# A change to a kernel

A Trainium2 kernel in raw Bass. Each change is traced through the code before it is run; then its result is given, and at the end why.

## The inputs

From the reference program:

~~~python
kernel_name = 'mk_adj_resnorm_d4_adj_r2_c8e243'
~~~

The reference program's inputs, by name, type and shape:

~~~text
x: float32 [4096, 64]
adj: float32 [4096, 4096]
L0_gnn_W: float32 [64, 64]
L0_gnn_b: float32 [64]
L1_gnn_W: float32 [64, 128]
L2_gnn_W: float32 [64, 64]
L2_gnn_Theta: float32 [64, 64]
L2_gnn_Wq: float32 [64, 64]
L2_gnn_bq: float32 [64]
L2_gnn_Wv: float32 [64, 64]
L2_gnn_bv: float32 [64]
L3_gnn_weight: float32 [64, 64]
L3_gnn_bias: float32 [64]
~~~

## The kernel

This version passes the check below. Parts that the changes do not touch are left out, as marked.

~~~python
import concourse.bass as bass
from concourse import mybir
from contextlib import ExitStack, contextmanager
import numpy as np
F32 = mybir.dt.float32
BF16 = mybir.dt.bfloat16
I32 = mybir.dt.int32
I16 = mybir.dt.int16
ALU = mybir.AluOpType
ACT = mybir.ActivationFunctionType
AX = mybir.AxisListType
P = 128
N = 4096
F = 64
NB = N // P
# ... lines 16 to 26 left out
ONE_EXPONENT_B = 2 ** 7
THETAS = [0.000244 + (1.0 - float(np.exp(-0.1 * it))) * (0.0003 - 0.000244) for it in range(2)]
class Step:
    def __init__(self, n, k, it, unroll, seq):
        self.n, self.k, self.it, self.unroll, self.seq = n, k, it, unroll, seq
        self.block = seq[n] if it is None else n + (seq[k] - k)
    def back(self, by):
        return Step(self.n - by, self.k - by, self.it, self.unroll, self.seq)
    def turn(self, slots, resident=0):
        before = len([m for m in range(resident, self.k) if (self.k - m) % slots == 0])
        return before if self.it is None else self.it * (self.unroll // slots) + before
def row_blocks(e, unroll, lead, body, seq=range(32)):
    groups = (NB - lead) // unroll
    assert lead + groups * unroll == NB
    assert len({seq[n] - n for n in range(lead, NB)}) == 1
    for n in range(lead):
        body(Step(n, n, None, unroll, seq))
    with e.Fori(0, groups) as it:
        for u in range(unroll):
            body(Step(it * unroll + (lead + u), lead + u, it, unroll, seq))
def last_step(n, seq=range(32)):
    return Step(n, n, None, 1, seq)
def wait(e, sem, value):
    if isinstance(value, int) and value <= 0:
        return
    e.wait_ge(sem, value)
def build(nc, d):
    ctx = ExitStack()
    with ctx:
        def sb(name, shape, dt=F32):
            return ctx.enter_context(nc.sbuf_tensor(name, shape, dt))
        ps = ctx.enter_context(nc.psum_tensor("ps", [P, 8, BANK], F32))
        res = sb("res", [P, NB, F])
        moved_block = sb("moved_block", [P, N])[:, :]
        moved = moved_block[:, 0:HALF].rearrange("p (n f) -> p n f", f=F)
        curT = moved_block[:, HALF:N]
        xw = sb("xw", [P, NB, F])
        spare = sb("spare", [P, 2, NB, F])
        cur = spare[:, 0, :, :]
        tmp = spare[:, 1, :, :]
        spare_block = spare[:, :, :, :].rearrange("p s n f -> p (s n f)")
        accT = sb("accT", [P, HALF])
        rows = sb("rows", [P, 2 * BANK])
        edgeT = sb("edgeT", [P, HALF])
        q2 = sb("query_twice", [P, N])
        x2 = sb("node_twice", [P, N])
        tally = edgeT[:, :].bitcast(BF16)
        stage = sb("stage", [P, 8, F])
        ident = sb("ident", [P, P])
        centre_w = sb("centre_w", [P, P])
        ident_b = sb("ident_b", [P, P], BF16)
        comp_b = sb("comp_b", [P, NB], BF16)
        ones = sb("ones", [P, 1])
        zeros_b = sb("zeros_b", [P, BANK], BF16)
        after_b = sb("after_b", [P, P], BF16)
        neg_ident_b = sb("neg_ident_b", [P, P], BF16)
        start_bias = sb("start_bias", [P, 1])
        less_one_exponent = sb("less_one_exponent", [P, 1])
        twice = sb("twice", [P, 7, P])
        w0, w1s, w1n, wq, wv, w2, w3 = (twice[:, i, :] for i in range(7))
        theta = sb("theta", [P, F])
        bv = sb("bv", [P, F])
        bq8 = sb("bq8", [P, 1])
        b0 = sb("b0", [P, 1])
        b3 = sb("b3", [P, 1])
        st = {n: sb(n, [P, NB]) for n in ("mean", "var", "std", "rdeg", "struct", "norm", "rnorm", "comp", "feat",
                                          "dv", "score", "node")}
        st["conn"], st["refuse"] = st["rdeg"], st["std"]
# ... lines 95 to 105 stand in the diff
        agg = [xw[:, 16 * s:16 * s + 16, :] for s in range(2)]
        stream = sb("stream", [P, 6, N])
        slot = [*(stream[:, s, :] for s in range(6)), q2[:, :], x2[:, :]]
        Hp = nc.dram_tensor("pruned", (NB, P, N), F32, kind="Internal").ap()
        starts_kept = nc.dram_tensor("row_starts", (P, N), BF16, kind="Internal").ap()
        def by_rows(m):
            return m.rearrange("(n p) c -> n p c", p=P)
        adj_b, adjT_b = by_rows(d["adj"]), by_rows(d["adjT"])
        @contextmanager
        def phase(name, ahead=()):
            made = list(ahead)
            def sem(n):
                s = nc.alloc_semaphore(f"{name}_{n}")
                made.append(s)
                return s
            with nc.Block() as block:
                yield block, sem
            nc.clear_and_free_semaphores(made)
            nc.all_engine_barrier()
        def loads_ahead(name):
            return [nc.alloc_semaphore(f"{name}_row_block_loaded{s}") for s in range(8)]
        nat4 = ps[:, 0:4, :].rearrange("p b (k f) -> p (b k) f", f=F)
        nat4b = ps[:, 4:8, :].rearrange("p b (k f) -> p (b k) f", f=F)
        fold4 = ps[:, 0:4, :].rearrange("p b c -> p (b c)")
        fold4b = ps[:, 4:8, :].rearrange("p b c -> p (b c)")
        def per_node(a):
            return a[:, :].unsqueeze(2).to_broadcast([P, NB, F])
        def per_node_part(a, k):
            return part(a, k).unsqueeze(2).to_broadcast([P, QB, F])
        def per_feature(a, blocks=NB):
            return a[:, :].unsqueeze(1).to_broadcast([P, blocks, F])
        def even_odd(a):
            return a.rearrange("p (c h q) -> p h c q", h=2, q=P)
# ... lines 139 to 161 left out
        def rows_to_columns(bank, before=lambda half: None):
# ... lines 163 to 272 left out
        def edge_products(sem, src, v_done, with_starts=False):
# ... lines 274 to 342 left out
            def make_starts(half):
                def make(act):
                    act.wait_ge(starts_counted, half + 1)
                    for c in range(4):
                        nc.scalar.activation(bank_of(tally, 4 * half + c).bitcast(I16), ps[:, c, :], ACT.Relu,
                                             bias=start_bias[:, :], scale=-float(ONE_EXPONENT_B))\
# ... lines 349 to 356 left out
        def edge_pass(block, sem, src, begun):
# ... lines 358 to 378 left out
            loaded = [*begun]
            places = (2, 3, 7, 6, 0, 1, 4, 5)
# ... lines 381 to 385 left out
            def _(sp):
                for n in range(8, NB):
                    sp.wait_ge(used, tenant(n)[-1] + 1)
                    sp.dma_start(slot[places[place(n)]], adj_b[n]).then_inc(loaded[place(n)], 16)
# ... lines 390 to 393 left out
            def _(pe):
# ... lines 395 to 397 left out
                for n in range(NB):
                    pe.wait_ge(loaded[place(n)], 16 * (len(tenant(n)) + 1))
                    if n % 8 == 0:
                        pe.wait_ge(v_taken, n // 8 + 1)
                    edge_block(n, slot[places[place(n)]]).then_inc(used, 1)
# ... lines 403 to 420 left out
        def two_halves(s):
            return slot[s].rearrange("p (n c) -> p n c", n=2)
# ... lines 423 to 446 left out
        SLOTS = 8
# ... lines 448 to 478 left out
        with phase("front") as (block, sem):
# ... lines 480 to 485 left out
            loaded = [sem(f"tile_loaded{s}") for s in range(SLOTS)]
# ... lines 487 to 517 left out
            def first_arrival(m):
                return loaded[m % SLOTS], 16 * (m // SLOTS + 1)
            def second_arrival(t):
                return loaded[t % SLOTS], 16 * (2 * TILES // SLOTS + t // SLOTS)
            def edge_arrival(n):
                return loaded[edge_place(n)], 16 * (4 * TILES // SLOTS - 1 + len(edge_tenant(n)) + 1)
            @block.sync
            def _(sp):
# ... lines 526 to 530 left out
                for m in range(2 * TILES):
# ... lines 532 to 534 left out
                    sp.dma_start(two_halves(m % SLOTS), pair_half(*first_tile(m))).then_inc(loaded[m % SLOTS], 16)
                for t in range(RESIDENT, 2 * TILES):
                    sp.wait_ge(used, 2 * TILES + t - SLOTS + 1)
                    sp.wait_ge(added, added_second[t - SLOTS])
                    sp.dma_start(two_halves(t % SLOTS), pair_half(*second_tile(t))).then_inc(loaded[t % SLOTS], 16)
                for n in range(NB):
# ... lines 541 to 545 left out
                    sp.dma_start(slot[edge_place(n)], adj_b[n]).then_inc(loaded[edge_place(n)], 16)
# ... lines 547 to 563 left out
            def _(pe):
# ... lines 565 to 573 left out
                def column_sums(src, half):
                    for e in range(2):
                        for c in range(4):
                            last = nc.tensor.matmul(ps[32 * c:32 * c + 1, 4 + half, :], ones[:, :],
# ... lines 578 to 657 left out
                for n in range(NB):
# ... lines 659 to 661 left out
                    edge_block(n, slot[edge_place(n)]).then_inc(used, 1)
# ... lines 663 to 697 left out
            def _(dve):
# ... lines 699 to 702 left out
                do(v.memset(ones[:, :], 1.0))
# ... lines 704 to 718 left out
                def count_tile(src, half, done, first):
                    counts = tally[:, HALF * half:HALF * half + HALF]
                    for e in range(2):
                        wait(dve, added, done - 2 + e)
# ... lines 723 to 755 left out
                for m in range(2 * TILES):
# ... lines 757 to 761 left out
                    else:
                        wait(dve, added, added_first[m] - 1)
                        if half in copied:
                            step = v.tensor_tensor(spare_block, slot[m % SLOTS], spare_block, ALU.add)
                        else:
# ... lines 767 to 769 left out
                            step = v.tensor_copy(spare_block, slot[m % SLOTS])
# ... lines 771 to 826 left out
        def global_softmax_scalar(act, sems):
            act.wait_ge(sems["bias_ready"], 1)
            nc.scalar.activation(st["score"][:, :], st["score"][:, :], ACT.Exp, bias=gl["gneg"][:, :],
                                 accum_out=gl["gsum"][:, :]).then_inc(sems["part_sum"], 1)
        starts = moved[:, :, :].rearrange("p n f -> p (n f)").bitcast(BF16)
        def half_blocks(m):
            half, k = divmod(m, HB)
            pair = adjT_b[NB - 2 - 2 * k:NB - 2 * k]
            return pair.rearrange("n p c -> p n c")[:, :, HALF * half:HALF * half + HALF]
        def two_half_blocks(s):
            return slot[(2, 3, 7, 0, 1, 4)[s]].rearrange("p (n c) -> p n c", n=2)
        SOFT = ("part_max", "all_max", "bias_ready", "part_sum", "all_sum")
        SL3 = 3
        CHUNK = 2 * BANK
        NC = N // CHUNK
        held = [*(stream[:, s, :] for s in range(3)), spare_block, moved_block]
        prod = [stream[:, 3 + s, :] for s in range(3)]
        def score_products(pe, t, scores_ready, chunk_used, stationary, operands):
            for c in range(NC):
                if t.n == 0:
                    pe.wait_ge(*operands[c])
                slot = (NC * t.k + c) % SL3
                wait(pe, chunk_used, t.n * NC + (c - 2))
                rows_n = slice(P * t.block, P * t.block + P)
                for h in range(2):
                    last = nc.tensor.matmul(ps[:, 2 * slot + h, :], stationary[F * h:F * h + F, rows_n],
                                            bank_of(edgeT[F * h:F * h + F, :], c), start=True, stop=True)
                last.then_inc(scores_ready, 1)
        def column_sums_begin():
            for half in range(2):
                nc.tensor.matmul(ps[:, 6 + half, :], zeros_b[:, 0:P], zeros_b[:, :],
                                 start=True, stop=False, skip_group_check=True)
        def take_all_rows(copy, half):
            return copy(rows[:, BANK * half:BANK * half + BANK], ps[:, 6 + half, :])
        def add_column_sums(w, src):
            for half in range(2):
                for g in range(4):
# ... lines 864 to 871 stand in the diff
                    between()
                dve.wait_ge(scores_ready, t.n * NC + (c + 1))
# ... lines 874 to 889 stand in the diff
                sem(n) for n in ("last_fold_ready", "last_fold_taken", "support_ready", "support_taken"))
            chain = sem("last_step")
            decay_ready, cleaned, weighed, summed, sup_split = (
                sem(n) for n in ("decay_ready", "decay_cleaned", "edges_weighed", "unit_summed", "support_split"))
            acc_taken, out_made, out_stored = sem("acc_taken"), sem("out_made"), sem("out_stored")
            out_norm = LayerNorm(lambda n: sem("out_" + n))
            SL, QC = 6, 4
            units = 2 * NB
            loaded, starts_loaded = next_ahead[0:SL], next_ahead[SL]
            clean = q2[:, 0:HALF]
            weight = [q2[:, HALF:N].bitcast(BF16)[:, HALF * i:HALF * i + HALF] for i in range(2)]
            support = [stream[:, 5, :].bitcast(BF16)[:, HALF * i:HALF * i + HALF].rearrange("p (n f) -> p n f", f=F)
                       for i in range(3)]
            @block.sync
            def _(sp):
                for m in range(SL, NB):
                    sp.wait_ge(weighed, 2 * QC * (m - SL + 1))
                    sp.dma_start(two_half_blocks(m % SL), half_blocks(m)).then_inc(loaded[m % SL], 16)
                for k in range(4):
                    sp.wait_ge(out_made, k + 1)
                    sp.dma_start(part(d["out"], k), part(cur, k)).then_inc(out_stored, 16)
                sp.wait_ge(out_stored, 64)
            @block.scalar
            def _(act):
                def clean_unit(u):
                    for c in range(QC):
                        act.wait_ge(decay_ready, QC * u + c + 1)
                        nc.scalar.activation(bank_of(clean, c).bitcast(I32), ps[:, c, :].bitcast(I32), ACT.Relu,
                                             bias=less_one_exponent[:, :], scale=1.0).then_inc(cleaned, 1)
                def take_fold(j):
                    act.wait_ge(fold_ready, j + 1)
                    nc.scalar.copy(bank_of(curT, TURN[j]), ps[:, 4 + j, :]).then_inc(fold_taken, 1)
                def take_support(j):
# ... lines 923 to 944 left out
            def _(dve):
# ... lines 946 to 954 left out
                for u in range(units):
                    m = u // 2
                    if u % 2 == 0:
                        dve.wait_ge(loaded[m % SL], 16 * (m // SL + 1))
                    wait(dve, summed, u - 1)
# ... lines 960 to 974 left out
                dve.wait_ge(summed, units)
# ... lines 976 to 982 left out
            def _(pe):
                def begin(half):
                    for c in range(QC):
                        wait(pe, cleaned, half * QC * (NB - 1) + half * (c + 1))
# ... lines 987 to 1028 left out
                for u in range(units):
# ... lines 1030 to 1041 left out
                    last.then_inc(summed, 1)
                pe.wait_ge(acc_taken, 4)
                project(nat4, accT, centre_w, out_norm.centred)
        for it in range(2):
            th = THETAS[it]
            last_it = it == 1
            with phase(f"i{it}_attend") as (block, sem):
                HELD = 5
                loaded = [sem(f"block_loaded{s}") for s in range(HELD)]
                scores_ready, chunk_used, max_ready = sem("scores_ready"), sem("chunk_used"), sem("max_ready")
                seen = sem("scores_seen")
                exp_done, rz_ready, summed = sem("exp_done"), sem("rz_ready"), sem("block_summed")
                edge_low, edge_high = sem("edge_low_taken"), sem("edge_high_taken")
                seq = [*((28, 29, 26, 27) if last_it else (26, 27, 28, 29)), 30, 31, *range(26)]
                R, LEAD = 3, 8
# ... lines 1057 to 1059 left out
                        nc.vector.tensor_copy(bank_of(edgeT, k), bank_of(fold4b, k)).then_inc(edge_low, 1)
                @block.scalar
                def _(act):
                    for k in (2, 3):
                        nc.scalar.copy(bank_of(edgeT, k), bank_of(fold4b, k)).then_inc(edge_high, 1)
                @block.sync
                def _(sp):
                    for n in range(R, NB):
                        wait(sp, chunk_used, (n - (HELD - 1)) * NC)
                        sp.dma_start(held[n % HELD], adj_b[seq[n]]).then_inc(loaded[n % HELD], 16)
                @block.tensor
                def _(pe):
                    def column_sum(t):
                        s = t.k % SL3
                        pe.wait_ge(rz_ready, t.n + 1)
                        add_column_sums(rz[:, s:s + 1], prod[s]).then_inc(summed, 1)
                    def body(t):
                        score_products(pe, t, scores_ready, chunk_used, q2,
                                       ((edge_low, 1), (edge_low, 2), (edge_high, 1), (edge_high, 2)))
                        if t.n == 0:
                            column_sums_begin()
                        if t.n >= 2:
                            column_sum(t.back(2))
                    for n in range(NB):
                        body(last_step(n, seq))
                    column_sum(last_step(NB - 2, seq))
                    column_sum(last_step(NB - 1, seq))
                @block.vector
                def _(dve):
                    def reciprocal(t):
                        s = t.k % SL3
                        dve.wait_ge(exp_done, t.n + 1)
                        nc.vector.reciprocal(rz[:, s:s + 1], zsum[:, s:s + 1]).then_inc(rz_ready, 1)
                    def body(t):
# ... lines 1094 to 1107 stand in the diff
                comp_ready, mask_ready, masked = sem("comp_ready"), sem("mask_ready"), sem("nodes_masked")
                comp_sems = {n: sem("comp_" + n) for n in SOFT}
                @block.scalar
                def _(act):
                    take_all_rows(nc.scalar.copy, 1).then_inc(high_taken, 1)
                    global_softmax_scalar(act, comp_sems)
                @block.gpsimd
                def _(pool):
                    global_softmax_pool(pool, comp_sems)
                @block.tensor
                def _(pe):
                    rows_to_columns(0, lambda half: pe.wait_ge((rows_taken, high_taken)[half], 1))\
                        .then_inc(att_ready, 1)
                    pe.wait_ge(comp_ready, 1)
                    for c in range(HB):
                        for h in range(2):
                            b = 2 * c + h
                            last = nc.tensor.matmul(fold4b[F * h:F * h + F, P * c:P * c + P],
                                                    comp_b[:, b:b + 1].to_broadcast([P, F]), ident_b[:, :],
                                                    start=True, stop=True)
                        if c % 4 == 3:
                            last.then_inc(mask_ready, 1)
                @block.vector
                def _(dve):
                    v = nc.vector
                    do = Chain(dve, chain)
                    take_all_rows(v.tensor_copy, 0).then_inc(rows_taken, 1)
                    do(v.tensor_scalar(st["score"][:, :], st["struct"][:, :], 0.5, None, ALU.mult))
                    dve.wait_ge(att_ready, 1)
                    do(v.tensor_scalar(st["mean"][:, :], columns(0), 0.5 / N, None, ALU.mult))
                    do(v.tensor_tensor(st["score"][:, :], st["mean"][:, :], st["score"][:, :], ALU.add))
                    global_softmax_vector(dve, do, comp_sems)
                    do(v.tensor_scalar(st["comp"][:, :], st["score"][:, :], th, None, ALU.is_ge))
                    v.tensor_copy(comp_b[:, :], st["comp"][:, :]).then_inc(comp_ready, 1)
                    do(v.tensor_scalar(st["refuse"][:, :], st["comp"][:, :], -REFUSE, REFUSE, ALU.mult, ALU.add))
                    do(v.tensor_tensor(st["feat"][:, :], st["norm"][:, :], st["comp"][:, :], ALU.mult))
                    do(v.tensor_scalar(st["feat"][:, :], st["feat"][:, :], FEAT_FLOOR, None, ALU.max))
                    for k in range(4):
# ... lines 1146 to 1160 stand in the diff
                moved_ready, deg_floor, deg_root = sem("moved_ready"), sem("deg_floor"), sem("deg_root")
                node_chain = sem("node_step")
                node_sems = {n: sem("node_" + n) for n in SOFT}
                chunk_loaded = [sem(f"chunk_loaded{s}") for s in range(3)]
                gathered, turned, aggT_taken, agg_turned, agg_scaled, scattered = (
                    sem(n) for n in ("gathered", "turned", "gathered_taken", "aggregate_turned",
                                     "aggregate_scaled", "scattered"))
                msg_taken, out_ready, out_taken = sem("msg_taken"), sem("out_ready"), sem("out_taken")
                next_ahead = [sem(f"last_layer_loaded{s}") for s in range(7)] if last_it else loads_ahead(f"i{it + 1}_edge")
                norm = LayerNorm(sem) if last_it else None
                chunk_slot = [spare_block, slot[6], slot[7]]
                groups, CH = 8, 4
                by_place = accT[:, :].rearrange("p (m q r) -> p q m r", q=4, r=32)
                turned_pair = [stream[:, 2 * y:2 * y + 2, :].rearrange("p s n -> p (s n)") for y in range(3)]
                def first_row(c):
                    return (24 + 8 * c) % NB
# ... lines 1177 to 1183 stand in the diff
                        g, c = divmod(x, CH)
                        rows_c = slice(first_row(c), first_row(c) + 8)
                        sp.dma_start(chunk_slot[x % 3].rearrange("p (n j) -> p n j", n=8),
# ... lines 1187 to 1202 stand in the diff
                            load_chunk(0)
                        if n == 29:
                            wait_stored(19)
                            load_chunk(1)
                    wait_stored(27)
                    sp.wait_ge(scores_ready, NB * NC)
                    load_chunk(2)
                    wait_stored(NB)
                    for x in range(3, groups * CH):
                        sp.wait_ge(gathered, x - 2)
                        sp.wait_ge(turned, x - 2)
                        load_chunk(x)
                    if last_it:
                        sp.wait_ge(gathered, groups * CH)
                        sp.dma_start(starts, starts_kept).then_inc(next_ahead[6], 16)
                    if last_it:
                        sp.wait_ge(scattered, groups - 1)
                        for m in range(3):
                            if m == 2:
                                sp.wait_ge(turned, groups * CH - 2)
                            sp.dma_start(two_half_blocks(m), half_blocks(m)).then_inc(next_ahead[m], 16)
                        sp.wait_ge(scattered, groups)
                        for m in range(3, 6):
                            sp.dma_start(two_half_blocks(m), half_blocks(m)).then_inc(next_ahead[m], 16)
                    else:
                        sp.wait_ge(scattered, groups - 1)
                        for n, s in ((0, 2), (1, 3)):
                            sp.dma_start(slot[s], adj_b[n]).then_inc(next_ahead[n], 16)
                        for n, s, x in ((2, 7, groups * CH - 3), (3, 6, groups * CH - 1)):
                            assert chunk_slot[x % 3] is slot[s]
                            sp.wait_ge(gathered, x + 1)
                            sp.wait_ge(turned, x + 1)
                            sp.dma_start(slot[s], adj_b[n]).then_inc(next_ahead[n], 16)
                        sp.wait_ge(scattered, groups)
                        for n, s in ((4, 0), (5, 1), (6, 4), (7, 5)):
                            sp.dma_start(slot[s], adj_b[n]).then_inc(next_ahead[n], 16)
                @block.tensor
# ... lines 1240 to 1246 stand in the diff
                        if t.n == 0:
                            column_sums_begin()
                        if t.n >= 2:
                            column_sum(t.back(2))
                    for n in range(NB):
                        body(last_step(n, seq))
                    column_sum(last_step(NB - 2, seq))
                    column_sum(last_step(NB - 1, seq))
                    pe.wait_ge(chunk_used, NB * NC)
                    rows_to_columns(5, lambda half: pe.wait_ge(rows_ready, half + 1)).then_inc(deg_ready, 1)
                    def gather(x):
                        g, c = divmod(x, CH)
                        if g == 0:
                            pe.wait_ge(moved_ready, c + 1)
                        src = chunk_slot[x % 3].rearrange("p (n j) -> p n j", n=8)
                        pe.wait_ge(chunk_loaded[x % 3], 16 * (x // 3 + 1))
                        if c == 0:
                            wait(pe, aggT_taken, g - 1)
                        if x == CH:
                            pe.wait_ge(copies_taken, 1)
                        for k in range(8):
                            h = k % 2
                            last = nc.tensor.matmul(ps[F * h:F * h + F, 4 + g % 2, :],
                                                    natural_block(moved, first_row(c) + k), src[:, k, :],
                                                    start=c == 0 and k < 2, stop=c == CH - 1 and k >= 6,
                                                    skip_group_check=True)
                        last.then_inc(gathered, 1)
                    def aggregate(g):
                        pe.wait_ge(aggT_taken, g + 1)
                        wait(pe, agg_scaled, 16 * g)
                        for b in range(16):
                            for q in range(4):
                                last = nc.tensor.matmul(
# ... lines 1280 to 1286 left out
                            if b % 4 == 0:
                                pe.wait_ge(agg_scaled, 16 * g + b + 4)
                            for h in range(2):
                                src = turned_pair[(2 * g + h) % 3].rearrange("p (n b r) -> p n b r", n=16, r=32)
                                for q in range(4):
                                    r = slice(32 * q, 32 * q + 32)
                                    last = nc.tensor.matmul(ps[F * h:F * h + F, q, :], agg[g % 2][r, b, :],
                                                            src[r, :, b, :], start=g == 0 and b == 0,
                                                            stop=g == groups - 1 and b == 15, skip_group_check=True)
                        last.then_inc(scattered, 1)
                    for g in range(groups):
                        for c in range(CH):
                            gather(CH * g + c)
                            if c == 0 and g > 0:
                                scatter(g - 1)
                        if g == 0:
                            pe.wait_ge(inverse_ready, 1)
                            for q in range(4):
                                for o in range(4):
                                    last = nc.tensor.matmul(
                                        ps[32 * o:32 * o + 32, 5, P + NB * q:P + NB * q + NB],
                                        ident[:, 32 * q:32 * q + 32], st["var"][:, :], start=True, stop=True)
                            last.then_inc(copies_ready, 1)
                        aggregate(g)
                    scatter(groups - 1)
                    pe.wait_ge(msg_taken, 4)
                    for pair in ((24, 16), (0, 8)) if last_it else ((0, 8), (24, 16)):
                        for k in range(8):
                            for n in pair:
                                h, m = divmod(place(n + k), 16)
                                at = 8 * TURN.index(n // 8) + k if last_it else n + k
                                last = nc.tensor.matmul(nat4b[:, at, :], accT[F * h:F * h + F, P * m:P * m + P],
                                                        theta[F * h:F * h + F, :], start=True, stop=True)
# ... lines 1320 to 1353 stand in the diff
                    act.wait_ge(deg_floor, 1)
                    nc.scalar.activation(st["dv"][:, :], st["dv"][:, :], ACT.Sqrt).then_inc(deg_root, 1)
                    act.wait_ge(summed, NB)
                    for half in range(2):
                        take_all_rows(nc.scalar.copy, half).then_inc(rows_ready, 1)
                    for g in range(groups):
                        act.wait_ge(gathered, CH * g + CH)
                        nc.scalar.copy(aggT[g % 2], ps[:, 4 + g % 2, :]).then_inc(aggT_taken, 1)
                        if g == 0:
                            act.wait_ge(copies_ready, 1)
                            nc.scalar.copy(inverse[:, :, :], ps[:, 5, P:2 * P].rearrange("p (q a) -> p a q", q=4))\
                                .then_inc(copies_taken, 1)
                            act.wait_ge(copies_taken, 1)
                        wait(act, scattered, g - 1)
                        for b in range(16):
                            if b % 8 == 0:
                                act.wait_ge(agg_turned, 2 * g + b // 8 + 1)
                            nc.scalar.activation(agg[g % 2][:, b, :], ps[:, 6 + b // 8, F * (b % 8):F * (b % 8) + F],
                                                 ACT.Copy, scale=inverse[:, slot_of_column_block(4 * g + b // 4), b % 4:b % 4 + 1])\
                                .then_inc(agg_scaled, 1)
                    act.wait_ge(scattered, groups)
                    for q in (0, 1):
                        nc.scalar.copy(by_place[:, q], ps[:, q, :].rearrange("p (m r) -> p m r", r=32))                            .then_inc(msg_taken, 1)
                @block.gpsimd
                def _(pool):
                    global_softmax_pool(pool, node_sems)
                @block.vector
                def _(dve):
                    v = nc.vector
                    do = Chain(dve, node_chain)
# ... lines 1384 to 1389 stand in the diff
                            .then_inc(turned, 1)
                    v.tensor_scalar(st["dv"][:, :], st["conn"][:, :], DEG_EPS, None, ALU.max).then_inc(deg_floor, 1)
                    do(v.tensor_tensor(st["score"][:, :], st["conn"][:, :], st["feat"][:, :], ALU.mult))
                    v.reduce_max(gl["gmax"][:, :], st["score"][:, :], AX.X).then_inc(node_sems["part_max"], 1)
                    dve.wait_ge(node_sems["all_max"], 1)
                    v.tensor_scalar(gl["gneg"][:, :], gl["gmaxall"][:, :], -1.0, None, ALU.mult)\
                        .then_inc(node_sems["bias_ready"], 1)
                    dve.wait_ge(deg_root, 1)
                    do(v.reciprocal(st["dv"][:, :], st["dv"][:, :]))
                    dve.wait_ge(node_sems["all_sum"], 1)
                    do(v.reciprocal(gl["grec"][:, :], gl["gsumall"][:, :]))
                    do(v.tensor_scalar(st["score"][:, :], st["score"][:, :], gl["grec"][:, :], None, ALU.mult))
                    do(v.scalar_tensor_tensor(out=st["node"][:, :], in0=st["score"][:, :], scalar=th,
                                              in1=st["comp"][:, :], op0=ALU.is_ge, op1=ALU.mult))
                    do(v.scalar_tensor_tensor(out=st["node"][:, :], in0=st["conn"][:, :], scalar=0.0,
                                              in1=st["node"][:, :], op0=ALU.is_gt, op1=ALU.mult))
                    do(v.tensor_tensor(st["node"][:, :], st["node"][:, :], st["dv"][:, :], ALU.mult))
                    for c in range(CH):
                        k = first_row(c) // QB
                        v.tensor_tensor(part(moved, k), part(xw, k), per_node_part(st["node"], k), ALU.mult)\
                            .then_inc(moved_ready, 1)
                    dve.wait_ge(deg_ready, 1)
                    do(v.tensor_scalar(st["var"][:, :], columns(5), DEG_EPS, None, ALU.max))
                    v.reciprocal(st["var"][:, :], st["var"][:, :]).then_inc(inverse_ready, 1)
                    for x in range(groups * CH):
                        turn(x)
                    dve.wait_ge(scattered, groups)
                    for q in (2, 3):
                        v.tensor_copy(by_place[:, q], ps[:, q, :].rearrange("p (m r) -> p m r", r=32))                            .then_inc(msg_taken, 1)
                    def message(i, k):
                        dve.wait_ge(out_ready, i // 2 + 1)
                        return v.scalar_tensor_tensor(out=part(cur, k), in0=part(nat4b, i if last_it else k), scalar=0.0,
                                                      in1=per_node_part(st["dv"], k), op0=ALU.max, op1=ALU.mult)
# ... lines 1423 to 1462 left out
~~~

## The check

Each version is built for the chip and then run in the instruction-level simulator with its race detector on. The run must end, and the outputs must be finite and agree with the reference within bounds. A version can fail by a data race, a semaphore race, a deadlock, NaN or inf, wrong values, a read of memory that it has not written, or a refusal by the build. The simulator fills memory that was never written with NaN and refuses most reads of bytes that still belong to an earlier tile. The race detector takes semaphore waits and drains, with what follows from them, as order. Queue order serves between TensorE's matmuls and transposes, except in the row-tile case below; on another engine it does not order a compute instruction's write after an earlier compute instruction's read, whatever the distance. It also counts as data races, when nothing orders them, two engines on one PSUM bank and 32-partition quadrant, reads included; two matmuls from different row tiles of one tiling mode into one bank and quadrant; and two Pool instructions in which different Q7 cores both read or both write the same 16 partitions, the cores being counted from each operand's start partition. A wait on an engine's compute instruction covers its earlier compute instructions. Most reads of SBUF or PSUM bytes last written under another tensor's name are refused, padding included.

## Change 1, to the kernel above

~~~diff
--- before.py
+++ after.py
@@ -95,11 +95,11 @@
         per_partition = sb("per_partition", [P, 6])
         gl = {n: per_partition[:, i:i + 1]
               for i, n in enumerate(("gmax", "gmaxall", "gneg", "gsum", "gsumall", "grec"))}
-        mx4 = sb("mx4", [P, 3, 4])
-        negmax = sb("negmax", [P, 3])
-        zsum = sb("zsum", [P, 3])
-        rz = sb("rz", [P, 3])
-        cut = sb("cut", [P, 3])
+        mx4 = sb("mx4", [P, 4, 4])
+        negmax = sb("negmax", [P, 4])
+        zsum = sb("zsum", [P, 4])
+        rz = sb("rz", [P, 4])
+        cut = sb("cut", [P, 4])
         both_w = sb("both_w", [P, P])
         inverse = sb("inverse", [P, NB, 4])
         aggT = [curT[:, BANK * s:BANK * s + BANK] for s in range(2)]
@@ -864,8 +864,7 @@
                     last = nc.tensor.matmul(ps[32 * g:32 * g + 1, 6 + half, :], w, bank_of(src, 4 * half + g),
                                             start=False, stop=False, skip_group_check=True)
             return last
-        def weighted_scores(dve, t, block_in, seen, scores_ready, chunk_used, max_ready, between=None):
-            s = t.k % SL3
+        def weighted_scores(dve, t, block_in, out, s, seen, scores_ready, chunk_used, max_ready, between=None):
             for c in range(NC):
                 slot = (NC * t.k + c) % SL3
                 if between and c == NC - 1:
@@ -874,16 +873,15 @@
                 dve.sem_inc(seen, 1)
                 cols = slice(CHUNK * c, CHUNK * c + CHUNK)
                 nc.vector.tensor_tensor_reduce(
-                    out=prod[s][:, cols], in0=ps[:, 2 * slot:2 * slot + 2, :].rearrange("p a b -> p (a b)"),
+                    out=out[:, cols], in0=ps[:, 2 * slot:2 * slot + 2, :].rearrange("p a b -> p (a b)"),
                     in1=block_in[:, cols], scale=1.0, scalar=NEG_HUGE, op0=ALU.mult, op1=ALU.max,
                     accum_out=mx4[:, s, c:c + 1]).then_inc(chunk_used, 1)
             dve.wait_ge(chunk_used, t.n * NC + NC)
             nc.vector.tensor_reduce(negmax[:, s:s + 1], mx4[:, s, :], AX.X, ALU.max, negate=True)\
                 .then_inc(max_ready, 1)
-        def exponentials(act, t, max_ready, exp_done):
-            s = t.k % SL3
+        def exponentials(act, t, out, s, max_ready, exp_done):
             act.wait_ge(max_ready, t.n + 1)
-            nc.scalar.activation(prod[s], prod[s], ACT.Exp, bias=negmax[:, s:s + 1],
+            nc.scalar.activation(out, out, ACT.Exp, bias=negmax[:, s:s + 1],
                                  accum_out=zsum[:, s:s + 1]).then_inc(exp_done, 1)
         def last_layer(block, sem, next_ahead, norm, msg_taken):
             fold_ready, fold_taken, sup_ready, sup_taken = (
@@ -1094,14 +1092,17 @@
                         if t.k >= R:
                             dve.wait_ge(loaded[t.k % HELD], 16 * (t.turn(HELD, R) + 1))
                         wait(dve, summed, t.n - 2)
-                        weighted_scores(dve, t, held[t.k % HELD], seen, scores_ready, chunk_used, max_ready,
+                        weighted_scores(dve, t, held[t.k % HELD], prod[t.k % SL3], t.k % SL3, seen, scores_ready,
+                                        chunk_used, max_ready,
                                         (lambda: reciprocal(t.back(1))) if t.k >= 1 else None)
                     for n in range(NB):
                         body(last_step(n, seq))
                     reciprocal(last_step(NB - 1, seq))
                 @block.scalar
                 def _(act):
-                    row_blocks(act, 3, LEAD, lambda t: exponentials(act, t, max_ready, exp_done), seq)
+                    def body(t):
+                        exponentials(act, t, prod[t.k % SL3], t.k % SL3, max_ready, exp_done)
+                    row_blocks(act, 3, LEAD, body, seq)
             with phase(f"i{it}_prune") as (block, sem):
                 rows_taken, att_ready, chain = sem("rows_taken"), sem("att_ready"), sem("dve_step")
                 high_taken = sem("high_rows_taken")
@@ -1146,15 +1147,25 @@
                         dve.wait_ge(mask_ready, k + 1)
                         v.tensor_tensor(bank_of(edgeT, k), bank_of(fold4b, k), bank_of(accT, k), ALU.mult)\
                             .then_inc(masked, 1)
-                HELD = 6
                 places = [held[0], held[1], held[4], held[2], held[3], q2[:, :]]
-                loaded = [sem(f"block_loaded{s}") for s in range(HELD)]
-                stored = [sem(f"block_stored{s}") for s in range(SL3)]
+                loaded = [sem(f"block_loaded{s}") for s in range(6)]
+                product = [*prod, held[2]]
+                stored = [sem(f"block_stored{s}") for s in range(4)]
                 scores_ready, chunk_used, max_ready = sem("scores_ready"), sem("chunk_used"), sem("max_ready")
                 seen = sem("scores_seen")
                 exp_done, cut_ready, pruned = sem("exp_done"), sem("cut_ready"), sem("pruned")
                 seq = [24, 25, 23, 21, 22, *range(26, NB), *range(21)]
-                R, LEAD = 5, 11
+                R = 5
+                def place_of(m):
+                    return m % 6 if m < 9 else (4, 5, 0, 1, 2)[(m - 9) % 5] if m < 24 else (5, 0, 1, 2)[m % 4]
+                def loads_before(m):
+                    return len([k for k in range(R, m) if place_of(k) == place_of(m)])
+                def product_of(n):
+                    return n % 3 if n < 5 else (3, 2, 0, 1)[(n - 5) % 4]
+                def stores_before(n, s):
+                    return len([k for k in range(n) if product_of(k) == s])
+                def load_behind(m):
+                    return m - 6 if m < 9 else m - 5 if m < 24 else m - 4
                 summed, rows_ready, deg_ready, inverse_ready, copies_ready, copies_taken = (
                     sem(n) for n in ("block_summed", "edge_sums_taken", "edge_sums_ready", "edge_inverse_ready",
                                      "inverse_copied", "inverse_taken"))
@@ -1177,7 +1188,7 @@
                 def place(n):
                     return (n + 8) % NB
                 def buffer(t):
-                    return places[t.k % HELD]
+                    return places[place_of(t.n)]
                 @block.sync
                 def _(sp):
                     def load_chunk(x):
@@ -1187,16 +1198,16 @@
                                      Hp[rows_c].rearrange("n p j -> p n j")[:, :, BANK * g:BANK * g + BANK])\
                             .then_inc(chunk_loaded[x % 3], 16)
                     def wait_stored(blocks):
-                        for s in range(SL3):
-                            sp.wait_ge(stored[s], 16 * len(range(s, blocks, SL3)))
+                        for s in range(4):
+                            sp.wait_ge(stored[s], 16 * stores_before(blocks, s))
                     def load(n):
-                        sp.dma_start(places[n % HELD], adj_b[seq[n]]).then_inc(loaded[n % HELD], 16)
+                        sp.dma_start(places[place_of(n)], adj_b[seq[n]]).then_inc(loaded[place_of(n)], 16)
                     load(R)
                     for n in range(NB):
                         sp.wait_ge(pruned, n + 1)
-                        sp.dma_start(Hp[seq[n]], prod[n % SL3]).then_inc(stored[n % SL3], 16)
+                        sp.dma_start(Hp[seq[n]], product[product_of(n)]).then_inc(stored[product_of(n)], 16)
                         for m in range(R + 1, NB):
-                            if n == m - HELD + (m >= 14) + (m >= 22):
+                            if n == load_behind(m):
                                 load(m)
                         if n == 28:
                             wait_stored(11)
@@ -1240,7 +1251,7 @@
                 def _(pe):
                     def column_sum(t):
                         pe.wait_ge(pruned, t.n + 1)
-                        add_column_sums(ones[:, :], prod[t.k % SL3]).then_inc(summed, 1)
+                        add_column_sums(ones[:, :], product[product_of(t.n)]).then_inc(summed, 1)
                     def body(t):
                         score_products(pe, t, scores_ready, chunk_used, x2,
                                        [(masked, c + 1) for c in range(NC)])
@@ -1320,34 +1331,43 @@
                         last.then_inc(out_ready, 1)
                 @block.vector
                 def _(dve):
-                    def prune(t):
-                        s = t.k % SL3
+                    def threshold(t):
+                        s = t.n % 4
                         dve.wait_ge(exp_done, t.n + 1)
                         nc.vector.scalar_tensor_tensor(
                             out=cut[:, s:s + 1], in0=zsum[:, s:s + 1], scalar=th,
                             in1=st["refuse"][:, bass.ds(t.block, 1)], op0=ALU.mult, op1=ALU.add)\
                             .then_inc(cut_ready, 1)
+                    def prune(t):
+                        s, kept = t.n % 4, product[product_of(t.n)]
                         dve.wait_ge(cut_ready, t.n + 1)
                         nc.vector.scalar_tensor_tensor(
-                            out=prod[s], in0=prod[s], scalar=cut[:, s:s + 1], in1=buffer(t),
+                            out=kept, in0=kept, scalar=cut[:, s:s + 1], in1=buffer(t),
                             op0=ALU.is_ge, op1=ALU.mult,
                             accum_out=st["conn"][:, bass.ds(t.block, 1)]).then_inc(pruned, 1)
                     def body(t):
-                        s = t.k % SL3
-                        if t.k >= R:
-                            dve.wait_ge(loaded[t.k % HELD], 16 * (t.turn(HELD, R) + 1))
-                        wait(dve, stored[s], t.turn(SL3) * 16)
-                        wait(dve, summed, t.n - 2)
-                        weighted_scores(dve, t, buffer(t), seen, scores_ready, chunk_used, max_ready)
-                        if t.k >= 1:
+                        s = product_of(t.n)
+                        if t.n >= R:
+                            dve.wait_ge(loaded[place_of(t.n)], 16 * (loads_before(t.n) + 1))
+                        if t.n == 5:
+                            dve.wait_ge(pruned, 4)
+                        wait(dve, stored[s], stores_before(t.n, s) * 16)
+                        tenants = [k for k in range(t.n) if product_of(k) == s]
+                        if tenants:
+                            dve.wait_ge(summed, tenants[-1] + 1)
+                        weighted_scores(dve, t, buffer(t), product[s], t.n % 4, seen, scores_ready, chunk_used,
+                                        max_ready, (lambda: threshold(t.back(1))) if t.n >= 1 else None)
+                        if t.n >= 1:
                             prune(t.back(1))
                     for n in range(NB):
                         body(last_step(n, seq))
+                    threshold(last_step(NB - 1, seq))
                     prune(last_step(NB - 1, seq))
                     dve.wait_ge(pruned, NB)
                 @block.scalar
                 def _(act):
-                    row_blocks(act, 3, LEAD, lambda t: exponentials(act, t, max_ready, exp_done), seq)
+                    for n in range(NB):
+                        exponentials(act, last_step(n, seq), product[product_of(n)], n % 4, max_ready, exp_done)
                 @block.scalar
                 def _(act):
                     global_softmax_scalar(act, node_sems)
@@ -1384,6 +1404,8 @@
                     def turn(x):
                         dve.wait_ge(chunk_loaded[x % 3], 16 * (x // 3 + 1))
                         y = x // 2
+                        if x == 2:
+                            dve.wait_ge(stored[3], 16 * stores_before(NB, 3))
                         if y >= 3:
                             dve.wait_ge(scattered, (y - 3) // 2 + 1)
                         v.transpose(turned_pair[y % 3][:, N * (x % 2):N * (x % 2) + N], chunk_slot[x % 3])\
~~~

### Trace

1. Hunks in order.
- `mx4`, `negmax`, `zsum`, `rz`, `cut` widen from 3 to 4 slots.
- `weighted_scores` and `exponentials` take `out` and `s` as arguments.
- The attend phase passes `prod[t.k % SL3]` and `t.k % SL3`.
- Prune set-up: `product = [*prod, held[2]]`, four `stored` semaphores, and new maps `place_of`, `loads_before`, `product_of`, `stores_before`, `load_behind`. `HELD` and `LEAD` go.
- Sync queue: `wait_stored`, `load`, the store, and the `load_behind` test.
- PE: `column_sum` reads `product[product_of(t.n)]`.
- DVE: `threshold` is split from `prune`, with new waits in `body`. ACT is unrolled by `last_step`.
- `turn` waits on `stored[3]` at x=2.

2. Space. Growth is 16 bytes for `mx4` and 4 for each of the other four, 32 per partition. The printed tensors, taking BANK=512 and HALF=2048, add up as follows. The large ones (res 8192, moved_block 16384, xw 8192, spare 16384, accT 8192, rows 4096, edgeT 8192, q2 and x2 32768, stage 2048, stream 98304) give 202752. The two [P,P] F32 matrices `ident` and `centre_w` give 1024. `ident_b`, `after_b` and `neg_ident_b` give 768, `zeros_b` 1024, `comp_b` 64, `twice` 3584, `theta` and `bv` 512, `st` 1536, `both_w` and `inverse` 1024, six one-word tensors 24, and `per_partition` 24. That makes 212336, plus 96 for the old slot tensors and now 128: 212464. The Trainium skill's SBUF page leaves about 208 KiB, 212992. If each tensor is rounded up to 32 bytes, the five changed ones occupy the same 192 bytes before and after, total 212704. It fits.

3. Attend. `s` and `out` are the values the function computed itself before. `row_blocks(act, 3, LEAD, body, seq)` still has LEAD 8 and 24/3 trips. The widened tensors are indexed 0..2 here. Nothing moves.

4. Names and places. `held` is stream0, stream1, stream2, spare_block, moved_block, so places 0..5 are stream0, stream1, moved_block, stream2, spare_block, q2. `product[3]` is stream2, which is place 3. Who else holds stream2? `place_of` for 0..8 is 0,1,2,3,4,5,0,1,2; from 9 it repeats 4,5,0,1,2 up to 23 (place 2); 24..31 are 5,0,1,2,5,0,1,2. Place 3 is used only by m=3, a resident block: attend's position 27 puts block 21 in held[2], and prune's `seq[3]` is 21.

5. Does the first product in stream2 overwrite adjacency still needed? `product_of` is 0,1,2,0,1 and then 3,2,0,1 repeating from n=5. Before n=5 writes, `dve.wait_ge(pruned, 4)` covers prune(3), the last reader, and weighted_scores(3) ahead of it. Prune(3) is issued at the end of body(4), so the wait is met.

6. Adjacency loads against earlier tenants. Load m is issued after `pruned >= load_behind(m)+1`.
- m=6: n=0, place 0, tenant 0. m=8: n=2, tenant 2.
- m=9: n=4, place 4, tenant 4. m=10: n=5, tenant 5. m=11: n=6, place 0, tenant 6. m=14: n=9, tenant 9.
- m=23: n=18, place 2, tenant 18. m=24: n=20, place 5, tenant 20.
- m=25: n=21, place 0, tenant 21. m=31: n=27, place 2, tenant 27.

Each tenant is pruned exactly by then, and every m from 6 to 31 has an n in 0..27. DVE waits `16 * (loads_before+1)`: m=9 wants 16 of `loaded[4]`, m=14 wants 32. Only one load per place is ever in flight, so partial counts of a later DMA cannot meet an earlier wait.

7. Product reuse. The readers of a product are ACT, DVE prune, PE and the store. Body(3): tenant 0, `stored[0]` 16, `summed` 1. Body(6): slot 2, tenant 2, 16 and `summed` 3. Body(7): slot 0, tenants 0 and 3, 32 and `summed` 4. Body(9): slot 3, tenant 5, 16 and `summed` 6. Body(31): slot 3+(26%4) steps through the tuple to index 2, so slot 0, tenant 27, `summed` 28. PE waits `pruned` before summing, so `summed` also orders prune; `stored` orders the DMA read. Each store of a slot is complete before the next in that slot, since body waits for it.

8. Could these waits form a cycle? Body(n) from n=9 needs column_sum(n-4), which PE issues in its body(n-2) after scores n-2; those want `chunk_used` up to 4(n-2)+1, already given by DVE body(n-2). column_sum(n-4) itself wants `pruned` n-3, from DVE body(n-3). For n=3, column_sum(0) is in PE body(2) and needs prune(0) from DVE body(1). Every edge points backwards. `threshold(n-1)` before chunk 3 waits `exp_done` n, which needs only max_ready from body(n-1).

9. Small slots, modulo 4. `mx4` and `negmax`: body(n+3) waited `exp_done` n+3, which follows ACT's reads and the reductions. `zsum`: exp(n+4) follows max_ready n+5, raised after DVE waited `cut_ready` n+1. `cut`: threshold(n+4) rewrites what prune(n) read on the same DVE, where queue order alone does not count. For threshold(4..7), the `pruned >= 4` wait of body(5) covers prune(0..3). threshold(8) in body(9) follows `summed` 6, covering prune(4). threshold(31) follows body(31)'s `summed` 28, covering prune(27). Ordered throughout.

10. Chunk loads. Chunk 0 goes into spare_block at n=28: last tenant 19. Its rows 24..31 sit at `seq` positions 0..10, covered by `wait_stored(11)`; slot 3 wants 32 there, for n=5 and 9. Chunk 1 goes into q2 at n=29, after `pruned` 30; last tenant 28. Rows 0..7 are positions 11..18, as `wait_stored(19)` covers. Chunk 2 goes into x2 after `scores_ready`. Chunk 3 onward follows `wait_stored(NB)`.

11. The transposes write stream0 and stream1 first, whose adjacency readers ended at `dve.wait_ge(pruned, NB)`. Turn(2) writes stream2, which the store of n=29 reads. `dve.wait_ge(stored[3], 16 * stores_before(NB, 3))` asks 112, for n=5,9,13,17,21,25,29, so it covers that store. PE's sums of stream2 precede `deg_ready`, which DVE waited for. Turn(3) into stream3 needs chunk 3, after all stores.

12. moved_block now holds adjacency until block 31. `moved` is written by DVE after `pruned` NB, and `aggT` by ACT after `gathered`, which follows `moved_ready`. No overlap.

13. Weighing. The arithmetic per block is the same, operands stay on partition 0 in SBUF under the same tensor names, and indices are plain integers. The riskiest new access is stream2 as fourth product; `dve.wait_ge(pruned, 4)` closes its start and the `stored[3]` wait its end. No fault survives, so a pass is expected.

Verdict before the run: it passes the check (chance of passing: 90 in 100).

### Result

The version passed the check. It also gave the right result on a Trainium2 chip.

## Why change 1 passed

A near version failed with a data race:

~~~text
RaceCondition: Single-core race (core 0)
READ(spare) without proper synchronization with prior op WRITE(spare) that updates i0_prune_chunk_loaded0 to 16, but this READ only waited on i0_prune_chunk_loaded0 >= 0 since its last clear or decrement (2 increments before that are not counted). The prior op is SDMA packets on HWDGE queue of SP (qSPDynamicHW) engines 0,1,2,3,4,5,6,7,8,9,10,11,12,13,14,15 (#177 on engine 0).
[cut]
~~~

From that version to this one:

~~~diff
--- before.py
+++ after.py
@@ -1158,5 +1158,5 @@
                 R = 5
                 def place_of(m):
-                    return m % 6 if m < 9 else (4, 5, 0, 1, 2)[(m - 9) % 5]
+                    return m % 6 if m < 9 else (4, 5, 0, 1, 2)[(m - 9) % 5] if m < 24 else (5, 0, 1, 2)[m % 4]
                 def loads_before(m):
                     return len([k for k in range(R, m) if place_of(k) == place_of(m)])
@@ -1166,5 +1166,5 @@
                     return len([k for k in range(n) if product_of(k) == s])
                 def load_behind(m):
-                    return m - 6 if m < 9 else m - 5 + (m >= 20)
+                    return m - 6 if m < 9 else m - 5 if m < 24 else m - 4
                 summed, rows_ready, deg_ready, inverse_ready, copies_ready, copies_taken = (
                     sem(n) for n in ("block_summed", "edge_sums_taken", "edge_sums_ready", "edge_inverse_ready",
~~~

The riskiest spot is the end of the prune phase, where chunk loads reuse buffers that hold adjacency. `chunk_slot` puts chunk 0 in `spare_block` (place 4) at n=28, behind `pruned` 29, and chunk 1 in `q2` (place 5) at n=29, behind `pruned` 30.

The line that keeps this right is `place_of`: from m=24 it uses `(5, 0, 1, 2)[m % 4]`. Place 4's last tenant is then 19 and place 5's is 28, both pruned by those waits.

The near version kept `(4, 5, 0, 1, 2)[(m - 9) % 5]` to the end, so block 29 went into place 4, loaded at n=25. `pruned` 29 covers only blocks 0 to 28, so chunk 0 overwrote `spare` while block 29 was still to be read. The message names that write (`i0_prune_chunk_loaded0` to 16) and a READ(spare) without order; the reader is likely the `prune` of block 29. Block 30 in `q2` under chunk 1 would be the same fault (not run).

The kernel before used m%6, which gave 28 and 29 as the last tenants, covered by the same waits.

The deciding rule, that a DMA may not overwrite a buffer before its last reader has finished, rests on the code's waits and the message.

The trace in hindsight. The forecast was right. Step 10 decided it ("last tenant 19", "last tenant 28"), resting on step 4's recounted place list; it closes exactly what broke the near version. Step 13 called stream2 the riskiest access, while the near run broke in `spare`; step 5's `pruned` 4 and step 11's 112 (seven stores: 5, 9, 13, 17, 21, 25, 29) recount correctly. Step 2's BANK and HALF come from left-out lines, stated as assumptions; its 212464 recounts, and the build's acceptance settles the space doubt. The simulator pass settles the order doubts of steps 7 to 9 for the checker; the chip run shows only a right result.

To carry over. When a rotation of buffers changes, list the last tenant of each buffer that a later load reuses, and check that the wait before that load covers that tenant's last read.
